# A change to a kernel

A Trainium2 kernel in raw Bass. Each change is traced through the code before it is run; then its result is given, and at the end why.

## The inputs

From the reference program:

~~~python
kernel_name = 'mk_adj_resnorm_d2_adj_r2_ad8b26'
_drawn_inputs = setup_inputs
def setup_inputs(seed: int=0):
    np.random.seed(seed)
    _w = jnp.asarray
    def _rec_inputs():
        import jax
        import jax.numpy as jnp
        _gk = jax.random.key(seed)
        x = -9.806e-05 + 1 * jax.random.normal(jax.random.fold_in(_gk, 1), (4096, 64), jnp.float32)
        _a = jax.random.bernoulli(jax.random.fold_in(_gk, 2), 0.000976562, (4096, 4096))
        _a = jnp.logical_or(_a, jnp.swapaxes(_a, -1, -2))
        _a = jnp.logical_or(_a, jnp.eye(4096, dtype=bool))
        adj = _a.astype(jnp.int32)
        return (x, adj)
    x, adj = _rec_inputs()
    def _L0_gnn_setup():
        import jax, jax.numpy as jnp
        import numpy as np
        ALPHA = 0.2
        NEG_BIG = -9000000000000000.0
        key = jax.random.key(seed)
        k1, k2, k3, k4, k5 = jax.random.split(key, 5)
        N, M, F_in, F_out = (4096, 4096, 64, 64)
        item_embs = jax.random.normal(k1, (N, F_in), dtype=jnp.float32)
        entity_embs = jax.random.normal(k2, (M, F_in), dtype=jnp.float32)
        adj = jax.random.randint(k3, (N, M), 0, 2, dtype=jnp.int32)
        W = jax.random.normal(k4, (F_in, F_out), dtype=jnp.float32)
        a = jax.random.normal(k5, (2 * F_out, 1), dtype=jnp.float32)
        return {'item_embs': item_embs, 'entity_embs': entity_embs, 'adj': adj, 'W': W, 'a': a}
    _L0_gnn_all = _L0_gnn_setup()
    _L0_gnn_in = {k: v for k, v in _L0_gnn_all.items() if k in ('entity_embs', 'W', 'a')}
    del _L0_gnn_all
    def _L1_gnn_setup():
        import jax, jax.numpy as jnp
        import numpy as np
        N = 6144
        IN_C = 64
        OUT_C = 64
        NEG_INF = -1000000000.0
        key = jax.random.key(seed)
        k1, k2, k3, k4 = jax.random.split(key, 4)
        x = jax.random.normal(k1, (N, IN_C), dtype=jnp.float32)
        edge_index = jax.random.randint(k2, (N, N), 0, 2, dtype=jnp.int32)
        weight_w = jax.random.normal(k3, (IN_C, OUT_C), dtype=jnp.float32) * (1.0 / np.sqrt(IN_C))
        weight_a = jax.random.normal(k4, (2 * OUT_C, 1), dtype=jnp.float32) * (1.0 / np.sqrt(OUT_C))
        bias = jnp.zeros((OUT_C,), dtype=jnp.float32)
        return {'x': x, 'edge_index': edge_index, 'weight_w': weight_w, 'weight_a': weight_a, 'bias': bias}
    _L1_gnn_all = _L1_gnn_setup()
    _L1_gnn_in = {k: v for k, v in _L1_gnn_all.items() if k in ('weight_w', 'weight_a', 'bias')}
    del _L1_gnn_all
    return {'x': x, 'adj': adj, 'L0_gnn_entity_embs': _L0_gnn_in['entity_embs'], 'L0_gnn_W': _L0_gnn_in['W'], 'L0_gnn_a': _L0_gnn_in['a'], 'L1_gnn_weight_w': _L1_gnn_in['weight_w'], 'L1_gnn_weight_a': _L1_gnn_in['weight_a'], 'L1_gnn_bias': _L1_gnn_in['bias']}
def setup_inputs(seed=0):
    import zlib
    import numpy as np
    out = dict(_drawn_inputs(seed))
    spreads = {'L1_gnn_bias': (0.0, 0.1)}
    factors = {}
    for name, (base, spread) in spreads.items():
        noise = np.random.default_rng([zlib.crc32(name.encode()), seed]).standard_normal(out[name].shape)
        drawn = base * np.exp(spread * noise) if base else spread * noise
        out[name] = jnp.asarray(drawn.astype(out[name].dtype))
    for name, factor in factors.items():
        out[name] = (out[name] * factor).astype(out[name].dtype)
    return out
~~~

## The kernel

This version passes the check below. Parts that the changes do not touch are left out, as marked.

~~~python
from contextlib import ExitStack
import concourse.bass as bass
from concourse import mybir
F32 = mybir.dt.float32
BF16 = mybir.dt.bfloat16
FP8 = mybir.dt.float8e4
I8 = mybir.dt.int8
I32 = mybir.dt.int32
ALU = mybir.AluOpType
ACT = mybir.ActivationFunctionType
AX = mybir.AxisListType
P = 128
ALPHAS = (0.2, 0.01)
LN_EPS = 1e-5
ONE_AS_INT8, HALF_AS_INT8 = 56.0, 48.0
MASK_MARGIN = 60.0
WIDTHS = ((4, 8, 8, 8, 4), (4, 8, 8, 8, 4))
SEEDS = ((29, 28, 28, 16, 26), (26, 18, 18, 10, 0))
def build(nc, x, adj, E, W0, a0, W1, a1, bias, out):
    N, F = x.shape
    F1 = F + 1
    G = 32
    JT = N // P
    chunks = [(l, sum(w[:c]), w[c]) for l, w in enumerate(WIDTHS) for c in range(len(w))]
    NCH = len(chunks)
    NC = len(WIDTHS[0])
    assert all(sum(w) == JT for w in WIDTHS)
    RT = max(max(w) for w in WIDTHS)
    CW = RT * P
    HALF = N // 2
    Q = 4
    QW = N // 2
    BY_ACT = (slice(0, 4), slice(4, 12, 2), slice(20, 28, 4))
    ACT_TILES = {rt for tiles in BY_ACT for rt in range(JT)[tiles]}
    AHEAD = 2 * (WIDTHS[0][0] + 1)
    SEED_AHEAD, NARROW_SEED_AHEAD = 2, 5
    LAG, NARROW_LAG = 2, 4
    SETUP_AT = 2
    SAVE_ACC, PROJECT, SAVE_O, TOTALS_W = 1, 3, 4, 5
    AFTER_WIDE = dict(reciprocal=7, elu=10, sums=13, squares=17, scores=22, rows=25)
    IN_LAST = dict(reciprocal=6, elu=9, sums=13, squares=17, scores=21, rows=23)
    IN_FIRST = dict(reciprocal=6, elu=8, sums=10, squares=13, scores=15, rows=17, maxima=19, second=21)
    IN_LAYER_1 = dict(reciprocal=7, sums=13, squares=18)
    BEHIND_FIRST = 2
    EARLY = (4, 5, 7, 8, 9, 10, 11, 12, 14, 15, 18, 19, 22, 24)
    GT = 4
    PB = 3
    ZB = 3
    AB = 3
    BANK = 512
    FIRSTS = (0, NC)
    LAST = NCH - 1
    KNOWN = JT - WIDTHS[0][-1]
    PART = WIDTHS[1][0]
    assert 2 * PART <= RT and PART // 2 * P <= 512 and max(w[0] for w in WIDTHS[1:]) == PART
    SPREAD = (NC - 2, NC - 1)
    u_scr = nc.dram_tensor("u_row_scratch", [N], BF16, kind="Internal").ap()
    s_scr = nc.dram_tensor("S_rows_scratch", [2, N], F32, kind="Internal").ap()
    with ExitStack() as ctx:
        def sb(name, shape, dt=F32):
            return ctx.enter_context(nc.sbuf_tensor(name, shape, dt))
        def sem(name):
            return ctx.enter_context(nc.semaphore(name))
        v = sb("v", [P, JT, N], FP8)
        v_bytes = v[:, :, :].bitcast(I8)
        adj_in = sb("adj_in", [P, AB, HALF], I32)
        u_row = sb("u_row", [P, N], BF16)
        S_row = sb("S_row", [P, 2, CW])
        PH = CW // 2 + 1
        Pm = sb("Pm", [P, 2 * PB * PH])
        VE = sb("VE", [P, JT, F])
        X = sb("X", [P, JT, F1])
        junk = sb("junk", [P, 2, QW], I8)
        D = sb("D", [P, 2, RT, P], BF16)
        identf = sb("identf", [P, P])
        identb = sb("identb", [P, P], BF16)
        o = sb("o", [P, RT, F1])
        tAB = sb("tAB", [P, RT * (F1 + F)])
        tA = tAB[:, 0:RT * F1].rearrange("p (r f) -> p r f", f=F1)
        tB = tAB[:, RT * F1:].rearrange("p (r f) -> p r f", f=F)
        acc_sums = tAB[:, 0:CW // 2]
        acc_dens = tAB[:, CW // 2:CW // 2 + 2 * P]
        wbc = sb("wbc", [P, 4, F])
        W1p = sb("W1p", [P, 2 * F1])
        W1_first = sb("W1_first", [P, F])
        pick = sb("pick", [P, 4])
        ones = sb("ones", [P, G])
        onesb = sb("onesb", [P, P], BF16)
        totW = sb("totW", [P, F1])
        t_col = sb("t_col", [P, JT])
        s_col = sb("s_col", [P, JT])
        S_col = sb("S_col", [P, 2, JT])
        tau_col = sb("tau_col", [P, 2, JT])
        ntau_col = sb("ntau_col", [P, 2, JT])
        ebias = sb("ebias", [P, 2, 2, JT])
        uS = sb("uS", [P, 2, JT])
        rowsU = sb("rowsU", [JT, P], BF16)
        rowsS = sb("rowsS", [JT, P])
        um = sb("um", [P, 2, RT, Q])
        um_known = sb("um_known", [P, PART])
        g_parts = sb("g_parts", [P, 2, PART], BF16)
        g_least = sb("g_least", [P, PART])
        part_weight = sb("part_weight", [P, 2 * PART])
        um8, T8, a8, A8, g8 = (sb(n, [P, RT]) for n in ("um8", "T8", "a8", "A8", "g8"))
        flag = sb("flag", [P, 2, RT])
        rden, tot1, mean, tot2, var, rstd, mhalf = (
            sb(n, [P, RT]) for n in ("rden", "tot1", "mean", "tot2", "var", "rstd", "mhalf"))
        u_unit = sb("u_unit", [P, JT])
# ... lines 109 to 125 left out
        SUMS = PART // 2 * P + 1
        assert all(w[0] == PART and 2 * w[0] <= RT for w in WIDTHS)
        totrep = tAB[F:2 * F, RT * (F1 + F) - 2 * P:]
        zps = ctx.enter_context(nc.psum_tensor("zps", [P, ZB, CW], F32))
        acc = ctx.enter_context(nc.psum_tensor("acc", [P, 2, BANK], F32))
# ... lines 131 to 146 left out
            sem(n) for n in ("ext_done", "ext_turned", "ext_diag_done", "ext_spread", "ebias_done"))
        uS_ready, uS_turned, rows_saved = sem("uS_ready"), sem("uS_turned"), sem("rows_saved")
        ones_set, totrep_saved = sem("ones_set"), sem("totrep_saved")
        totW_done, totW_saved = sem("totW_done"), sem("totW_saved")
        norm2_done, bound_done = sem("norm2_done"), sem("bound_done")
        parts_done, weights_done = sem("parts_done"), sem("weights_done")
        tanh_done, compared, max_done, D_ready = sem("tanh_done"), sem("compared"), sem("max_done"), sem("D_ready")
        turned, z_done, exp_done, pv_done = sem("turned"), sem("z_done"), sem("exp_done"), sem("pv_done")
        seed_done = sem("seed_done")
        acc_saved, proj_done, o_saved = sem("acc_saved"), sem("proj_done"), sem("o_saved")
        flag_added, rden_done, elu_in = sem("flag_added"), sem("rden_done"), sem("elu_in")
        negative_done, elu_done = sem("negative_done"), sem("elu_done")
        y_done, mean_done, sq_done, var_done = sem("y_done"), sem("mean_done"), sem("sq_done"), sem("var_done")
        rstd_done, new_done = sem("rstd_done"), sem("new_done")
        sprod_done, tprod_done = sem("sprod_done"), sem("tprod_done")
        dve_chain, pool_chain = sem("dve_chain"), sem("pool_chain")
        block = ctx.enter_context(nc.Block())
        def layer(C):
            return chunks[C][0]
        def at(what, C):
            table = IN_FIRST if C == NC else IN_LAYER_1 if layer(C) else IN_LAST if C == NC - 1 else AFTER_WIDE
            return table.get(what)
        def R(C):
            return chunks[C][2]
        def xcols(C):
            return slice(chunks[C][1], chunks[C][1] + chunks[C][2])
        def rows(C):
            return slice(chunks[C][1] * P, (chunks[C][1] + chunks[C][2]) * P)
        def written(event):
            return 32 * min(event, SPREAD[0]) + 16 * max(event - SPREAD[0], 0)
        def segments(C):
            if C == NC:
                first_spread = rows(SPREAD[0]).start
                ends = [0, first_spread // 2, first_spread, KNOWN * P, N]
            elif C == NC + 1:
                ends = [0, QW, KNOWN * P, N]
            else:
                ends = [0, QW, N]
            return [slice(a, b) for a, b in zip(ends, ends[1:])]
        users = []
        for C in range(NCH):
            for J in range(JT):
                if C - 1 in FIRSTS:
                    users += [("totals W", layer(C))] * (J == TOTALS_W)
                if C:
                    users += [("sums", C - 1)] * (J == PROJECT)
                    if J == at("rows", C):
                        users += [("rows", C - 1)] + [("u", C - 1)] * (C - 1 in SPREAD)
                users += [("step", JT * C + J)]
        users += [("sums", LAST)]
        def narrow(C):
            return R(C) * P <= BANK
        def one_bank(user):
            return user[0] == "step" and narrow(user[1] // JT)
        place, users_before = {}, {}
        bank_user, next_bank = [None] * (2 * ZB), 0
        for user in users:
            n = 1 if one_bank(user) else 2
            next_bank += next_bank % n
            banks = [b % (2 * ZB) for b in range(next_bank, next_bank + n)]
            place[user] = banks[0]
            users_before[user] = [u for u in dict.fromkeys(bank_user[b] for b in banks) if u]
            for b in banks:
                bank_user[b] = user
            next_bank += n
        def buf(what, number):
            return place[what, number] // 2
        def mask_of(k):
            b = place["step", k]
            return zps[:, b // 2, b % 2 * BANK:b % 2 * BANK + R(k // JT) * P]
        def wait_buf(eng, what, number):
            for before, m in users_before[what, number]:
                eng.wait_ge({"step": exp_done, "sums": o_saved, "rows": rows_saved,
                             "totals W": totW_saved, "u": u_saved}[before],
                            {"rows": m + 2, "u": JT // GT + m - SPREAD[0] + 1}.get(before, m + 1))
        Pm_at, Pm_step_before = [], []
        half_step, next_half = [-1] * (2 * PB), 0
        for k in range(JT * NCH):
            n = 1 if narrow(k // JT) else 2
            next_half += next_half % n
            halves = [h % (2 * PB) for h in range(next_half, next_half + n)]
            Pm_at.append(halves[0] * PH)
            Pm_step_before.append(max(half_step[h] for h in halves))
            for h in halves:
                half_step[h] = k
            next_half += n
        def Pm_of(k, first, cols):
            return Pm[:, Pm_at[k] + first:Pm_at[k] + first + cols]
        seeded_steps = set()
        for C in range(NCH):
            may = [k for k in range(JT * C, JT * (C + 1)) if users_before["step", k]
                   and all(what == "step" and m >= JT * C for what, m in users_before["step", k])]
            n = min(SEEDS[layer(C)][C - FIRSTS[layer(C)]], len(may))
            seeded_steps |= {k for i, k in enumerate(may) if (i + 1) * n // len(may) > i * n // len(may)}
        def seed_ahead(C):
            return NARROW_SEED_AHEAD if narrow(C) else SEED_AHEAD
        seeds_at = {}
        for k in sorted(seeded_steps):
            seeds_at.setdefault(max(users_before["step", k][-1][1] + 1, k - seed_ahead(k // JT)), []).append(k)
        def seeded(k):
            return k in seeded_steps
        def seeds(k):
            return sum(seeded(i) for i in range(k))
        def wait_v(eng, H):
            by_act = sum(h // 2 in ACT_TILES for h in range(H + 1))
            if H // 2 in ACT_TILES:
                eng.wait_ge(tanh_done, by_act)
            else:
                eng.wait_ge(compared, H + 1 - by_act)
        def wait_S(eng, C):
            if C < 2:
                eng.wait_ge(S_first_landed[C], 16)
            else:
                eng.wait_ge(S_landed[C % 2], 16 * (C // 2))
        def group_tiles(C):
            return 2 if R(C) > 4 else 1
        def diagonals_of(C):
            return C + 1 + (C > NC)
        def flags_of(C):
            return C + 1 + (C >= NC)
        def u_bank(g):
            return zps[:, g // 2 % ZB, g % 2 * BANK:(g % 2 + 1) * BANK]
        def stored(C):
            return 16 * (C - NC + 1)
        def halves_at(C, J):
            if C + 1 >= NC:
                return []
            first, end = max(AHEAD, 2 * chunks[C + 1][1]), 2 * (chunks[C + 1][1] + R(C + 1))
            return [h for h in range(first, end) if (h - first) * 27 // (end - first) == J]
        def pieces_at(C, J):
            nxt = C + 1
            if C == NC - 1:
                early = [(NC, r, q) for q in range(2) for r in range(R(NC))] + [(NC + 1, r, 0) for r in range(R(NC + 1))]
                late = [(NC, r, 2) for r in range(R(NC))]
                return [piece for piece, step in zip(early, EARLY) if step == J] + \
                       [piece for i, piece in enumerate(late) if at("rows", C) + 2 + i == J]
            if C == NC:
                n = R(nxt)
                open_ = [(nxt, r, 0) for r in range(len(EARLY) - 2 * R(NC), n)] + [(nxt, r, 1) for r in range(n)]
                return [piece for i, piece in enumerate(open_) if 1 + i * 18 // len(open_) == J] + \
                       [(NC, r, 3) for r in range(R(NC)) if at("maxima", C) + r // 2 == J] + \
                       [(nxt, r, 2) for r in range(n) if at("second", C) + 1 + r * 7 // n == J]
            if nxt == NCH:
                return []
            n = 2 * R(nxt)
            return [(nxt, i // 2, i % 2) for i in range(n) if i * 29 // n + 1 == J]
        EXT_T, EXT_S = (0, slice(0, 2)), (1, slice(2, 3))
        def ext_places(event):
            n, cols = event
            w = cols.stop - cols.start
            return w, acc[0:w, 0, 0:P], acc[:, 0, 2 * P + 4 * n:2 * P + 4 * n + w]
        def chain(eng, sem_, count):
            def link(ins):
                count[0] += 1
                ins.then_inc(sem_, 1)
                eng.wait_ge(sem_, count[0])
            return link
        @block.sync
        def _(sp):
            def load_half(H):
                if H >= AB:
                    wait_v(sp, H - AB)
                sp.dma_start(adj_in[:, H % AB, :], adj[H // 2 * P:(H // 2 + 1) * P, H % 2 * HALF:(H % 2 + 1) * HALF])\
                    .then_inc(adj_landed[H % AB], 16)
            def load_S(C):
                if C >= 2:
                    sp.wait_ge(z_done, JT * (C - 1) - seeds(JT * (C - 1)))
                    sp.wait_ge(seed_done, seeds(JT * (C - 1)))
                if layer(C):
                    sp.wait_ge(scr_written, written(C - NC + 1))
                sp.dma_start(S_row[:, C % 2, 0:R(C) * P], s_scr[layer(C):layer(C) + 1, rows(C)]
                             .broadcast_to([P, R(C) * P])).then_inc(S_landed[C % 2], 16)
            def store_rows(C):
                sp.wait_ge(rows_saved, C + 2)
                if C not in SPREAD:
                    sp.dma_start(u_scr[rows(C)].rearrange("(n m) -> n m", m=P), rowsU[0:R(C), :])\
                        .then_inc(scr_written, 16)
                sp.dma_start(s_scr[1, rows(C)].rearrange("(n m) -> n m", m=P), rowsS[0:R(C), :])\
                    .then_inc(scr_written, 16)
            def load_u(C):
                sp.dma_start(u_row[:, rows(C)], u_scr[rows(C)].rearrange("(one n) -> one n", one=1)
                             .broadcast_to([P, R(C) * P])).then_inc(u_landed[C], 16)
            def store_out(C):
                sp.wait_ge(new_done, C + 1)
                sp.dma_start(out[rows(C), :].rearrange("(r p) f -> p r f", p=P), tB[:, 0:R(C), :])\
                    .then_inc(out_written, 16)
            sp.dma_start(wraw[:, 0, :], W0).then_inc(w_loaded, 16)
            for k in range(2):
                sp.dma_start(acol[:, k:k + 1], a0[k * F:(k + 1) * F, :]).then_inc(w_loaded, 16)
# ... lines 336 to 362 left out
        def epilogue(eng, ns, link, C, sums=None, squares=None, inverse=None):
# ... lines 364 to 367 left out
            def per_row(t):
                return t.unsqueeze(2).broadcast_to(b3)
            def per_feature(t):
                return t.unsqueeze(1).broadcast_to(b3)
            eng.wait_ge(totW_saved, layer(C) + 1)
            eng.wait_ge(proj_done, C + 1)
            eng.wait_ge(D_ready, flags_of(C))
# ... lines 375 to 387 left out
            if C == 0:
                eng.wait_ge(x_loaded, 16)
            if layer(C) == 0:
                ns.tensor_tensor(tBf, h, xs, ALU.add).then_inc(elu_in, 1)
                eng.wait_ge(negative_done, C + 1)
# ... lines 393 to 395 left out
                ns.tensor_tensor(tBf, tBf, h, ALU.add).then_inc(y_done, 1)
            else:
                ns.tensor_tensor(tBf, h, xs, ALU.add).then_inc(y_done, 1)
            if C == LAST:
# ... lines 400 to 402 left out
            ns.tensor_tensor(tAf, tBf, tBf, ALU.mult).then_inc(sq_done, 1)
            (squares if C == LAST else inverse)(C)
            eng.wait_ge(rstd_done, C + 1)
            ns.tensor_tensor(xs if layer(C) == 0 else tBf, tBf, per_row(rstd[:, 0:n]), ALU.mult).then_inc(new_done, 1)
            if layer(C) == 0 and C not in SPREAD:
                eng.wait_ge(new_done, C + 1)
                ns.tensor_tensor(tAf, xs, per_feature(wbc[:, 2, :]), ALU.mult).then_inc(sprod_done, 1)
                ns.tensor_tensor(tBf, xs, per_feature(wbc[:, 3, :]), ALU.mult).then_inc(tprod_done, 1)
        def reciprocal(C):
            nc.vector.wait_ge(flag_added, C + 1)
            nc.vector.reciprocal(rden[:, 0:R(C)], o[:, 0:R(C), F]).then_inc(rden_done, 1)
        @block.gpsimd
        def _(pool):
# ... lines 416 to 432 left out
            def inverse(C):
                pool.wait_ge(var_done, C + 1)
                g.tensor_tensor(rstd[:, 0:R(C)], var[:, 0:R(C)], mhalf[:, 0:R(C)], ALU.pow).then_inc(rstd_done, 1)
# ... lines 436 to 452 left out
            for C in range(NCH):
# ... lines 454 to 456 left out
                if C == LAST:
                    inverse(C)
                else:
                    epilogue(pool, g, link, C, inverse=inverse)
        @block.scalar
        def _(act):
# ... lines 463 to 473 left out
            def convert(H):
                act.wait_ge(adj_landed[H % AB], 16 * (H // AB + 1))
                a.activation(v[:, H // 2, H % 2 * HALF:(H % 2 + 1) * HALF], adj_in[:, H % AB, :], ACT.Tanh,
                             bias=tanh_bias[:, :], scale=40.0, saturate=False).then_inc(tanh_done, 1)
            def save_rows(C):
                act.wait_ge(uS_turned, C + 2)
                if C:
                    act.wait_ge(scr_written, written(C))
                else:
                    act.wait_ge(S_first_written, 16)
                if C not in SPREAD:
                    a.activation(rowsU[0:R(C), :], zps[0:R(C), buf("rows", C), 0:P], ACT.Copy)
                a.activation(rowsS[0:R(C), :], zps[0:R(C), buf("rows", C), BANK:BANK + P], ACT.Copy)\
                    .then_inc(rows_saved, 1)
            def save_u(g, sl):
                act.wait_ge(uspread_done, g + 1)
                a.activation(u_row[:, sl], u_bank(g)[:, 0:sl.stop - sl.start], ACT.Copy).then_inc(u_saved, 1)
            def save_spread_u(C):
                act.wait_ge(uspread_done, JT // GT + C - SPREAD[0] + 1)
                act.wait_ge(max_done, 2 * JT)
                a.activation(u_row[:, rows(C)], zps[:, buf("u", C), 0:R(C) * P], ACT.Copy).then_inc(u_saved, 1)
            def weigh_parts():
                act.wait_ge(parts_done, 1)
                a.activation(part_weight[:, :], part_weight[:, :], ACT.Exp).then_inc(weights_done, 1)
            def save_totals(l):
                act.wait_ge(acc_saved, FIRSTS[l] + 1)
                for part in range(1 + l):
                    last = a.activation(totrep[:, part * P:(part + 1) * P],
                                        tAB[F:2 * F, (part + 1) * SUMS - 1:(part + 1) * SUMS].broadcast_to([F, P]),
                                        ACT.Copy)
                last.then_inc(totrep_saved, 1)
            def save_totals_W(l):
                act.wait_ge(totW_done, l + 1)
                if l:
                    act.wait_ge(flag_added, NC)
                a.activation(totW[:, 0:F], zps[:, buf("totals W", l), 0:F], ACT.Copy)\
                    .then_inc(totW_saved, 1)
            def save_acc(C):
# ... lines 512 to 517 left out
                if C == NC:
                    a.activation(tAB[:, 0:2 * SUMS].rearrange("p (part i) -> p part i", part=2), acc[:, :, 0:SUMS],
                                 ACT.Copy).then_inc(acc_saved, 1)
                    return
                cols = SUMS if C == 0 else w
                sums = a.activation(acc_sums[:, 0:cols], acc[:, 0, 0:cols], ACT.Copy)
                if layer(C):
                    sums.then_inc(acc_saved, 1)
                    return
# ... lines 527 to 529 left out
            def save_o(C):
# ... lines 531 to 536 left out
                if C == NC:
# ... lines 538 to 543 left out
                    return
                if layer(C):
                    for s in range(2):
                        last = a.activation(o[:, s * h:(s + 1) * h, :], z[:, 0:h * 2 * P]
# ... lines 548 to 556 left out
            def elu_exp(C):
                act.wait_ge(elu_in, C + 1)
                a.activation(tA[:, 0:R(C), 0:F], tB[:, 0:R(C), :], ACT.Relu, scale=-1.0).then_inc(negative_done, 1)
                act.wait_ge(negative_done, C + 1)
                a.activation(o[:, 0:R(C), 0:F], tA[:, 0:R(C), 0:F], ACT.Exp, scale=-1.0).then_inc(elu_done, 1)
# ... lines 562 to 568 left out
            for C in range(NCH):
                act.wait_ge(ebias_done, 3 + 3 * (C >= NC) + 3 * (C > NC))
                wait_S(act, C)
                for J in range(JT):
                    k = JT * C + J
                    if C:
# ... lines 575 to 578 left out
                        if J == at("elu", C):
                            elu_exp(C - 1)
                        if layer(C - 1) == 0 and J == at("rows", C) + 1:
                            save_rows(C - 1)
                            if C - 1 in SPREAD:
                                save_spread_u(C - 1)
                    if C - 1 in FIRSTS and J == PROJECT:
                        save_totals(layer(C))
                    if C - 1 in FIRSTS and J == TOTALS_W + 1:
                        save_totals_W(layer(C))
                    if C == NC and J == KNOWN - seed_ahead(C):
                        act.wait_ge(ebias_done, 9)
                    if C == NC and J == KNOWN:
                        weigh_parts()
                    for H in halves_at(C, J):
                        if H // 2 in ACT_TILES:
                            convert(H)
                    for n in seeds_at.get(k, []):
                        wait_buf(act, "step", n)
                        a.activation(mask_of(n), S_row[:, C % 2, 0:R(C) * P], ACT.Relu,
                                     bias=ntau_col[:, layer(C), n % JT:n % JT + 1]).then_inc(seed_done, 1)
                    if seeded(k):
                        act.wait_ge(turned, k + 1)
                    else:
                        act.wait_ge(z_done, k + 1 - seeds(k))
                    if Pm_step_before[k] >= 0:
                        act.wait_ge(pv_done, Pm_step_before[k] + 1)
                    a.activation(Pm_of(k, 0, R(C) * P), mask_of(k), ACT.Exp,
                                 bias=ebias[:, layer(C), int(seeded(k)), J:J + 1])\
                        .then_inc(exp_done, 1)
            save_acc(LAST)
            save_o(LAST)
        @block.vector
        def _(dve):
# ... lines 613 to 634 left out
            def ext_out(event):
                n, cols = event
                if cols.start == 0:
                    link(d.tensor_reduce(ext[:, 0:1], t_col[:, :], AX.X, ALU.max))
                    link(d.tensor_reduce(ext[:, 1:2], t_col[:, :], AX.X, ALU.min))
                if cols.stop == 3:
                    link(d.tensor_reduce(ext[:, 2:3], s_col[:, :], AX.X, ALU.min))
                negated = slice(max(cols.start, 1), cols.stop)
                d.tensor_scalar(ext[:, negated], ext[:, negated], -1.0, None, ALU.mult).then_inc(ext_done, 1)
            def ext_max(event):
                n, cols = event
                w, turned_ext, spread = ext_places(event)
                dve.wait_ge(ext_turned, n + 1)
                link(d.tensor_reduce(ext_row[0:w, :], turned_ext, AX.X, ALU.max))
                d.tensor_scalar(ext_diag[0:w, 0:w], identf[0:w, 0:w], ext_row[0:w, 0:1], None, ALU.mult)\
                    .then_inc(ext_diag_done, 1)
            def ext_in(event):
                n, cols = event
                w, turned_ext, spread = ext_places(event)
                dve.wait_ge(ext_spread, n + 1)
                link(d.tensor_copy(g3[:, cols], spread))
            def t_scalars(l, g):
                link(d.tensor_scalar(tmin[:, l:l + 1], g[1], -1.0, None, ALU.mult))
                link(d.tensor_tensor(halfR[:, l:l + 1], g[0], g[1], ALU.add))
                link(d.tensor_scalar(halfR[:, l:l + 1], halfR[:, l:l + 1], 0.5, MASK_MARGIN, ALU.mult, ALU.add))
            def s_scalars(l, g):
                al = ALPHAS[l]
                link(d.tensor_scalar(Alo1[:, :], g[2], -(1.0 - al), None, ALU.mult))
                link(d.scalar_tensor_tensor(Alo2[:, :], g[0], -al, Alo1[:, :], ALU.mult, ALU.add))
                link(d.scalar_tensor_tensor(Alo[:, :], g[0], -1.0, Alo2[:, :], ALU.mult, ALU.min))
                link(d.tensor_tensor(K[:, l:l + 1], Alo[:, :], halfR[:, l:l + 1], ALU.subtract))
            def t_columns(l, cols):
                al = ALPHAS[l]
                link(d.tensor_scalar(tau_col[:, l, cols], t_col[:, cols], 1.0 - al, None, ALU.mult))
                d.tensor_scalar(ntau_col[:, l, cols], t_col[:, cols], al - 1.0, None, ALU.mult).then_inc(ebias_done, 1)
            def s_columns(l, cols):
                al = ALPHAS[l]
                link(d.tensor_scalar(S_col[:, l, cols], s_col[:, cols], -(1.0 - al), None, ALU.mult))
                d.tensor_scalar(ebias[:, l, 0, cols], t_col[:, cols], al, K[:, l:l + 1], ALU.mult, ALU.add)\
                    .then_inc(ebias_done, 1)
                d.tensor_scalar(ebias[:, l, 1, cols], t_col[:, cols], K[:, l:l + 1], None, ALU.add)\
                    .then_inc(ebias_done, 1)
            def norms():
                link(d.tensor_tensor(wsq, wbc[:, 2:4, :], wbc[:, 2:4, :], ALU.mult))
                link(d.tensor_reduce(norm2[:, :], wsq, AX.X, ALU.add))
                d.tensor_scalar(norm2[:, :], norm2[:, :], 1.01 * F, 1.0, ALU.mult, ALU.add).then_inc(norm2_done, 1)
            def bounds():
                dve.wait_ge(bound_done, 1)
                g = bound[:, 1:2], bound[:, 1:2], bound[:, 0:1]
                link(d.tensor_scalar(uoff[:, 1:2], bound[:, 1:2], 1.0, None, ALU.add))
                t_scalars(1, g)
                s_scalars(1, g)
            def compare(H):
                dve.wait_ge(adj_landed[H % AB], 16 * (H // AB + 1))
                d.tensor_scalar(v[:, H // 2, H % 2 * HALF:(H % 2 + 1) * HALF], adj_in[:, H % AB, :], 0.0, 0.5,
                                ALU.is_gt, ALU.subtract, saturate=False).then_inc(compared, 1)
            maxima = [0]
            def row_max(C, r, q):
# ... lines 693 to 695 left out
                cols = segments(C)[q]
                if layer(C) == 0:
                    wait_v(dve, 2 * rt + q)
                if C == 0:
                    dve.wait_ge(u_saved, (q + 1) * QW // (GT * P))
                if C in (NC, NC + 1):
                    for c in range(NC):
                        if cols.start < rows(c).stop and rows(c).start < cols.stop:
                            if c in SPREAD:
                                dve.wait_ge(u_saved, JT // GT + c - SPREAD[0] + 1)
                            else:
                                dve.wait_ge(u_landed[c], 16)
                if at >= 2:
                    dve.wait_ge(max_done, at - 1)
                d.tensor_tensor_reduce(out=junk[:, at % 2, 0:cols.stop - cols.start],
                                       in0=v_bytes[:, rt, cols], in1=u_row[:, cols], scale=1.0, scalar=-3.0e38,
                                       op0=ALU.mult, op1=ALU.max, accum_out=um[:, C % 2, r, q:q + 1])\
                    .then_inc(max_done, 1)
            def row_terms(C, qs):
                l, xc, n = layer(C), xcols(C), R(C)
                al = ALPHAS[l]
                um8_, T_, a_, A_, g_ = (b[:, 0:n] for b in (um8, T8, a8, A8, g8))
                dve.wait_ge(max_done, maxima[0])
                link(d.tensor_reduce(um8_, um[:, C % 2, 0:n, qs], AX.X, ALU.max))
                link(d.tensor_tensor(T_, um8_, u_unit[:, xc], ALU.mult))
                link(d.tensor_scalar(T_, T_, uoff[:, l:l + 1], tmin[:, l:l + 1], ALU.subtract, ALU.max))
                link(d.scalar_tensor_tensor(a_, T_, -al, S_col[:, l, xc], ALU.mult, ALU.subtract))
                link(d.scalar_tensor_tensor(A_, T_, -1.0, a_, ALU.mult, ALU.min))
                link(d.scalar_tensor_tensor(g_, A_, K[:, l:l + 1], g_unit[:, xc], ALU.subtract, ALU.mult))
            def write_diagonals(C, first):
                for r in range(R(C)):
                    last = d.tensor_scalar(D[:, C % 2, first + r, :], identb[:, :], g8[:, r:r + 1], None, ALU.mult)
                last.then_inc(D_ready, 1)
            def write_flags(C, um8_):
                if C >= 2:
                    dve.wait_ge(flag_added, C - 1)
                link(d.tensor_scalar(flag[:, C % 2, 0:R(C)], um8_, 0.0, 1.0, ALU.is_lt, ALU.mult))
            def diagonals(C):
                row_terms(C, slice(0, len(segments(C)) - (C == NC)))
                if C >= 2:
                    dve.wait_ge(turned, JT * (C - 1))
                if C - 2 in SPREAD:
                    dve.wait_ge(uspread_done, JT // GT + C - 2 - SPREAD[0] + 1)
                if C == NC:
                    link(d.tensor_copy(um_known[:, :], um8[:, 0:PART]))
                    d.tensor_copy(g_parts[:, 0, :], g8[:, 0:PART])
                else:
                    write_flags(C, um8[:, 0:R(C)])
                write_diagonals(C, 0)
            def second_diagonals():
                row_terms(NC, slice(len(segments(NC)) - 1, len(segments(NC))))
                write_diagonals(NC, PART)
                link(d.tensor_copy(g_parts[:, 1, :], g8[:, 0:PART]))
                link(d.tensor_tensor(um_known[:, :], um_known[:, :], um8[:, 0:PART], ALU.max))
                write_flags(NC, um_known[:, :])
                link(d.tensor_tensor(g_least[:, :], g_parts[:, 0, :], g_parts[:, 1, :], ALU.min))
                for part in range(2):
                    last = d.tensor_tensor(part_weight[:, part * PART:(part + 1) * PART], g_least[:, :],
                                           g_parts[:, part, :], ALU.subtract)
                last.then_inc(parts_done, 1)
            def u_diagonals(C):
                n = R(C)
                dve.wait_ge(turned, JT * (C + 1))
                dve.wait_ge(uS_ready, C + 2)
                d.tensor_tensor(D[:, C % 2, 0:n, :], identb[:, :].unsqueeze(1).broadcast_to([P, n, P]),
                                uS[:, 0, 0:n].unsqueeze(2).broadcast_to([P, n, P]), ALU.mult).then_inc(udiag_done, 1)
            def sums(C):
                dve.wait_ge(y_done, C + 1)
                link(d.tensor_reduce(tot1[:, 0:R(C)], tB[:, 0:R(C), :], AX.X, ALU.add))
                d.tensor_scalar(mean[:, 0:R(C)], tot1[:, 0:R(C)], -1.0 / F, None, ALU.mult).then_inc(mean_done, 1)
            def squares(C):
                dve.wait_ge(sq_done, C + 1)
                link(d.tensor_reduce(tot2[:, 0:R(C)], tA[:, 0:R(C), 0:F], AX.X, ALU.add))
                d.tensor_scalar(var[:, 0:R(C)], tot2[:, 0:R(C)], 1.0 / F, LN_EPS, ALU.mult, ALU.add)\
                    .then_inc(var_done, 1)
# ... lines 771 to 788 left out
            ext_in(EXT_T)
            link(d.tensor_scalar(uoff[:, 0:1], g3[:, 1:2], 1.0, None, ALU.add))
            d.tensor_scalar(uS[:, 0, :], t_col[:, :], uoff[:, 0:1], None, ALU.add).then_inc(uT_ready, 1)
            dve.wait_ge(uT_turned, 1)
            d.tensor_copy(rowsU[:, :], acc[0:JT, 1, 3 * P:4 * P]).then_inc(uT_saved, 1)
            extremes = g3[:, 0:1], g3[:, 1:2], g3[:, 2:3]
            t_scalars(0, extremes)
            t_columns(0, slice(0, JT))
            dve.wait_ge(x_loaded, 16)
            link(d.tensor_tensor(xprod, X[:, :, 0:F], wbc[:, 0, :].unsqueeze(1).broadcast_to([P, JT, F]), ALU.mult))
            link(d.tensor_reduce(s_col[:, :], xprod, AX.X, ALU.add))
            d.tensor_scalar(uS[:, 1, :], s_col[:, :], -(1.0 - ALPHAS[0]), None, ALU.mult).then_inc(uS_ready, 1)
            ext_out(EXT_S)
            dve.wait_ge(memsets, 11)
            for n in range(2 * R(0)):
                if n == 1:
                    dve.wait_ge(uS_turned, 1)
                    d.tensor_copy(rowsS[:, :], acc[0:JT, 1, 0:P]).then_inc(rows_saved, 1)
                    ext_max(EXT_S)
                if n == 2:
                    ext_in(EXT_S)
                    s_scalars(0, extremes)
                    s_columns(0, slice(0, JT))
                row_max(0, n // 2, n % 2)
            diagonals(0)
            for C in range(NCH):
                wait_S(dve, C)
                nxt = C + 1
                for J in range(JT):
                    k = JT * C + J
                    if C:
                        if J == at("reciprocal", C) + BEHIND_FIRST * (C - 1 in FIRSTS):
                            reciprocal(C - 1)
                        if J == at("sums", C):
                            sums(C - 1)
                        if J == at("squares", C):
                            squares(C - 1)
                        if J == at("scores", C):
                            scores(C - 1)
                            if C - 1 in SPREAD:
                                cols = slice(0 if C == NC - 1 else KNOWN, xcols(C - 1).stop)
                                u_diagonals(C - 1)
                                t_columns(1, cols)
                                s_columns(1, cols)
                    elif J == 8:
                        norms()
                    elif J == 14:
                        bounds()
                    if not seeded(k):
                        dve.wait_ge(turned, k + 1)
                        z = mask_of(k)
                        d.scalar_tensor_tensor(z, S_row[:, C % 2, 0:R(C) * P], tau_col[:, layer(C), J:J + 1], z,
                                               ALU.max, ALU.add).then_inc(z_done, 1)
                    for H in halves_at(C, J):
                        if H // 2 not in ACT_TILES:
                            compare(H)
                    if C == NC and J == at("second", C):
                        second_diagonals()
                    for piece in pieces_at(C, J):
                        row_max(*piece)
                    if J == JT - 2 and nxt < NCH:
                        diagonals(nxt)
            epilogue(dve, d, link, LAST, sums, squares)
        @block.tensor
        def _(pe):
            t = nc.tensor
            pe.wait_ge(w_loaded, 96)
            pe.wait_ge(ident_done, 2)
            for l in range(2):
                last = t.transpose(zps[0:F, l, 0:F], wraw[:, l, :], identf[0:F, 0:F])
            last.then_inc(wT_turned, 1)
            pe.wait_ge(arep_done, 4)
            pe.wait_ge(wT_saved, 1)
            for k in range(4):
                last = t.matmul(zps[:, 1, BANK + k * F:BANK + (k + 1) * F], arep[:, k, :], wT[:, k // 2, :],
                                start=True, stop=True)
            last.then_inc(wbc_done, 1)
            def turn_rows(C):
                pe.wait_ge(uS_ready, C + 2)
                wait_buf(pe, "rows", C)
                z, n = buf("rows", C), R(C)
                if C not in SPREAD:
                    t.transpose(zps[0:n, z, 0:P], uS[:, 0, 0:n], identf[:, :])
                t.transpose(zps[0:n, z, BANK:BANK + P], uS[:, 1, 0:n], identf[:, :]).then_inc(uS_turned, 1)
            def spread_u_rows(g):
                if g >= 2 * ZB:
                    pe.wait_ge(u_saved, g - 2 * ZB + 1)
                for i in range(GT):
                    n = g * GT + i
                    last = t.matmul(u_bank(g)[:, i * P:(i + 1) * P], identb[0:JT, n:n + 1].broadcast_to([JT, P]),
                                    rowsU[:, :], start=True, stop=True)
                last.then_inc(uspread_done, 1)
            def spread_u(C):
                pe.wait_ge(udiag_done, C - SPREAD[0] + 1)
                wait_buf(pe, "u", C)
                for r in range(0, R(C), GT):
                    last = t.matmul(zps[:, buf("u", C), r * P:(r + GT) * P], onesb[:, :],
                                    D[:, C % 2, r:r + GT, :].rearrange("p n m -> p (n m)"), start=True, stop=True)
                last.then_inc(uspread_done, 1)
            def turn_ext(event):
                n, cols = event
                w, turned_ext, spread = ext_places(event)
                pe.wait_ge(ext_done, n + 1)
                t.transpose(turned_ext, ext[:, cols], identf[:, :]).then_inc(ext_turned, 1)
            def spread_ext(event):
                n, cols = event
                w, turned_ext, spread = ext_places(event)
                pe.wait_ge(ext_diag_done, n + 1)
                t.matmul(spread, ones[0:w, 0:1].broadcast_to([w, P]), ext_diag[0:w, 0:w], start=True, stop=True)\
                    .then_inc(ext_spread, 1)
            def totals_W(l):
                pe.wait_ge(totrep_saved, l + 1)
                wait_buf(pe, "totals W", l)
                if l:
                    pe.wait_ge(W1p_done, 2)
                for part in range(1 + l):
                    last = t.matmul(zps[:, buf("totals W", l), 0:F], totrep[:, part * P:(part + 1) * P],
                                    (identf[F:2 * F, F:2 * F], W1p[F:2 * F, F1:F1 + F])[l],
                                    start=part == 0, stop=part == l)
                last.then_inc(totW_done, 1)
            def project(C):
                pe.wait_ge(acc_saved, C + 1)
                wait_buf(pe, "sums", C)
                z = buf("sums", C)
                if layer(C):
                    pe.wait_ge(W1p_done, 2)
                    for r in range(R(C) // 2 * (1 + (C == NC))):
                        at = r * P + int(C == NC and r >= PART // 2)
                        last = t.matmul(zps[:, z, r * 2 * P:r * 2 * P + 2 * F1], tAB[:, at:at + P],
                                        W1p[:, :], start=True, stop=True)
                    last.then_inc(proj_done, 1)
                    return
                for r in range(R(C) // 2):
                    t.matmul(zps[:, z, r * P:(r + 1) * P], acc_sums[:, r * P:(r + 1) * P],
                             identf[:, :], start=True, stop=True)
                n, groups = group_tiles(C), R(C) // group_tiles(C)
                for r in range(n):
                    last = t.matmul(zps[:, z, BANK + r * 4:BANK + r * 4 + groups],
                                    acc_dens[0:groups * G, r * P:(r + 1) * P], pick[0:groups * G, 0:groups],
                                    start=True, stop=True)
                last.then_inc(proj_done, 1)
            def product(k):
                C, J = k // JT, k % JT
                if J == 0:
                    if C == 0:
                        pe.wait_ge(rows_saved, 1)
                    else:
                        pe.wait_ge(acc_saved, C)
                pe.wait_ge(exp_done, k + 1)
                V, w = (VE[:, J, :], X[:, J, 1:F1])[layer(C)], R(C) // 2 * P
                second = C == NC and J >= KNOWN
                first, end = J == KNOWN * second, J == JT - 1 or (C == NC and J == KNOWN - 1)
                if C in FIRSTS and J == 0:
                    pe.wait_ge(ones_set, layer(C) + 1)
                for s in range(2):
                    cols = SUMS if C in FIRSTS else w
                    for f in range(0, F, G):
                        last = t.matmul(acc[s * F + f:s * F + f + G, int(second), 0:cols], V[:, f:f + G],
                                        Pm_of(k, s * w, cols), start=first, stop=end)
                if layer(C):
                    last.then_inc(pv_done, 1)
                    return
                w = group_tiles(C) * P
                for q in range(R(C) * P // w):
                    last = t.matmul(acc[q * G:(q + 1) * G, 1, 0:w], ones[:, :],
                                    Pm_of(k, q * w, w), start=first, stop=end)
                last.then_inc(pv_done, 1)
            def last_product(C, J, of):
                if narrow(C) and of == C:
                    return JT * C + J - (NARROW_LAG if J % 2 else JT)
                return JT * C + J - LAG
            pe.wait_ge(memsets, 12)
            turn_ext(EXT_T)
            spread_ext(EXT_T)
            pe.wait_ge(uT_ready, 1)
            t.transpose(acc[0:JT, 1, 3 * P:4 * P], uS[:, 0, 0:JT], identf[:, :]).then_inc(uT_turned, 1)
            pe.wait_ge(uT_saved, 1)
            pe.wait_ge(wbc_saved, 1)
            for g in range(JT // GT):
                spread_u_rows(g)
            pe.wait_ge(uS_ready, 1)
# ... lines 970 to 975 left out
            for C in range(NCH):
                pe.wait_ge(D_ready, diagonals_of(C))
                for J in range(JT):
                    k = JT * C + J
                    if C - 1 in FIRSTS and J == TOTALS_W:
                        totals_W(layer(C))
                    if C:
                        if J == PROJECT:
                            project(C - 1)
                        if J == at("rows", C):
                            turn_rows(C - 1)
                            if C - 1 in SPREAD:
                                spread_u(C - 1)
                    second = C == NC and J >= KNOWN
                    if second and J == KNOWN:
                        pe.wait_ge(D_ready, diagonals_of(C) + 1)
                    if seeded(k):
                        pe.wait_ge(seed_done, seeds(k) + 1)
                    else:
                        wait_buf(pe, "step", k)
                    mask = mask_of(k)
                    for r in range(R(C)):
                        last = t.matmul(mask[:, r * P:(r + 1) * P],
                                        v[:, chunks[C][1] + r, J * P:(J + 1) * P], D[:, C % 2, PART * second + r, :],
                                        start=(r * P % BANK == 0 and not seeded(k)), stop=True,
                                        skip_group_check=True)
                    last.then_inc(turned, 1)
                    while next_product <= last_product(C, J, next_product // JT):
# ... lines 1004 to 1008 left out
_INS = ["x", "adj", "L0_gnn_entity_embs", "L0_gnn_W", "L0_gnn_a", "L1_gnn_weight_w", "L1_gnn_weight_a", "L1_gnn_bias"]
def kernel(**inputs):
# ... lines 1011 to 1015 left out
    for name in _INS:
        a = _np.ascontiguousarray(inputs[name])
        arrays[f"in_{name}"] = a
        args.append(nc.dram_tensor(f"in_{name}", a.shape, mybir.dt.from_np(a.dtype), kind="ExternalInput").ap())
    out = nc.dram_tensor("out", inputs["x"].shape, F32, kind="ExternalOutput").ap()
# ... lines 1021 to 1024 left out
~~~

## The check

Each version is built for the chip and then run in the instruction-level simulator with its race detector on. The run must end, and the outputs must be finite and agree with the reference within bounds. A version can fail by a data race, a semaphore race, a deadlock, NaN or inf, wrong values, a read of memory that it has not written, or a refusal by the build. The simulator fills memory that was never written with NaN and refuses most reads of bytes that still belong to an earlier tile. The race detector takes semaphore waits and drains, with what follows from them, as order. Queue order serves between TensorE's matmuls and transposes, except in the row-tile case below; on another engine it does not order a compute instruction's write after an earlier compute instruction's read, whatever the distance. It also counts as data races, when nothing orders them, two engines on one PSUM bank and 32-partition quadrant, reads included; two matmuls from different row tiles of one tiling mode into one bank and quadrant; and two Pool instructions in which different Q7 cores both read or both write the same 16 partitions, the cores being counted from each operand's start partition. A wait on an engine's compute instruction covers its earlier compute instructions. Most reads of SBUF or PSUM bytes last written under another tensor's name are refused, padding included.

## Change 1, to the kernel above

~~~diff
--- before.py
+++ after.py
@@ -15,7 +15,7 @@
 ONE_AS_INT8, HALF_AS_INT8 = 56.0, 48.0
 MASK_MARGIN = 60.0
 WIDTHS = ((4, 8, 8, 8, 4), (4, 8, 8, 8, 4))
-SEEDS = ((29, 28, 28, 16, 26), (26, 18, 18, 10, 0))
+SEEDS = ((29, 28, 28, 16, 24), (26, 18, 18, 10, 0))
 def build(nc, x, adj, E, W0, a0, W1, a1, bias, out):
     N, F = x.shape
     F1 = F + 1
@@ -234,15 +234,18 @@
             return Pm[:, Pm_at[k] + first:Pm_at[k] + first + cols]
         seeded_steps = set()
         for C in range(NCH):
-            may = [k for k in range(JT * C, JT * (C + 1)) if users_before["step", k]
-                   and all(what == "step" and m >= JT * C for what, m in users_before["step", k])]
+            first = JT * C if layer(C) or not narrow(C) else 0
+            may = [k for k in range(JT * C + 2 * (first < JT * C), JT * (C + 1)) if (users_before["step", k] or C == 0)
+                   and all(what == "step" and m >= first for what, m in users_before["step", k])]
             n = min(SEEDS[layer(C)][C - FIRSTS[layer(C)]], len(may))
             seeded_steps |= {k for i, k in enumerate(may) if (i + 1) * n // len(may) > i * n // len(may)}
         def seed_ahead(C):
             return NARROW_SEED_AHEAD if narrow(C) else SEED_AHEAD
         seeds_at = {}
         for k in sorted(seeded_steps):
-            seeds_at.setdefault(max(users_before["step", k][-1][1] + 1, k - seed_ahead(k // JT)), []).append(k)
+            C, J = k // JT, k % JT
+            free = max((m + 1 for what, m in users_before["step", k]), default=0)
+            seeds_at.setdefault(max(JT * C, free, k - min(seed_ahead(C), J // 2 + 1)), []).append(k)
         def seeded(k):
             return k in seeded_steps
         def seeds(k):
@@ -876,7 +879,7 @@
                 for i in range(GT):
                     n = g * GT + i
                     last = t.matmul(u_bank(g)[:, i * P:(i + 1) * P], identb[0:JT, n:n + 1].broadcast_to([JT, P]),
-                                    rowsU[:, :], start=True, stop=True)
+                                    rowsU[:, :], start=i == 0, stop=True, skip_group_check=True)
                 last.then_inc(uspread_done, 1)
             def spread_u(C):
                 pe.wait_ge(udiag_done, C - SPREAD[0] + 1)
~~~

### Trace

1. The diff, hunk by hunk.
 - `SEEDS[0][4]` goes 26 → 24 (chunk C=4: narrow, layer 0).
 - `may`: for narrow layer-0 chunks (C=0 and C=4) `first` becomes 0. C=0 admits steps with no previous bank user. C=4 starts at J=2 and admits steps whose bank was last used by a C=3 step.
 - `seeds_at`: the ACT step that issues a seed becomes `max(JT*C, free, k - min(seed_ahead(C), J // 2 + 1))`. This touches zps banks, `seed_done` and `exp_done`.
 - `spread_u_rows`: `start=i == 0`, with `skip_group_check=True`, on `u_bank(g)`.

2. `spread_u_rows`. Are columns P.. of the bank still right? The i=0 matmul clears the whole bank's bits and sets columns 0–127. Matmuls i=1..3 find clear bits and overwrite, as the Trainium skill's PSUM page states for matmuls without `first_mm`. Afterwards all 512 columns have set bits on all four quadrants. g=0..7 covers banks 0–5, then 0 and 1 again, so each of the six banks ends fully set. That is what a seeded first use needs, since its mask matmuls run with start false. Values are right and seeding works.

3. C=0 selection. `may` is all 32 steps and n=29. The unseeded indices are i=0 (29//32=0), i=10 (290//32 = 319//32 = 9) and i=21 (609//32 = 638//32 = 19). So k=0, 10 and 21 stay on DVE. Issue points: k=1 and 2 at 0, k=3 and 4 at 1, k=5 and 6 at 2, k=7 and 8 at 3, k=9 at 4, k=11 at 6. They never decrease, so `seed_done` counts match step order here.

4. Is the C=0 seed write ordered after ACT's own `save_u` reads of the same banks? `wait_buf` yields no wait for k=1..5, and ACT queue order does not count. DVE's `row_max(0,0,1)` waits `u_saved` ≥ 2·2048//512 = 8. `s_columns` at n=2 comes after it and brings `ebias_done` to 3. ACT opens C=0 with `act.wait_ge(ebias_done, 3 ...)`. That chain covers all eight `save_u` reads, and `ntau_col[:, 0]` as well, and `wait_S` covers `S_row`. Closed.

5. Bank placement up to C=4. C=0 uses 32 single banks, so next_bank=32. C=1 has 35 two-bank users (32 steps, sums, rows, totals W); C=2 and C=3 have 34 each. 103·2=206, so C=4 begins at 238, and 238 % 6 = 4. The last C=3 steps: k=125 on banks 4,5; k=126 on 0,1; k=127 on 2,3.
 C=4: J0 bank 4, J1 bank 5, J2 bank 0 (number 240). At J3 "sums" needs an even number: 241 → 242, banks 2,3, so bank 1 is skipped. Then J3 bank 4, J4 bank 5, J5 bank 0, J6 bank 1, J7 and J8 banks 2,3, J9 bank 4.

6. `may` for C=4. Predecessors: J2 ← step 126; J3 ← 128; J4 ← 129; J5 ← 130; J6 ← 126 (bank 1 was skipped); J7 and J8 ← sums, excluded; J9..J22 ← steps. At J23, rows takes banks 0,1 and u takes 2,3; J23 and J24 land on banks 4,5 ← steps; J25..J28 follow rows or u and are excluded; J29..J31 ← steps. The count is 5+14+2+3 = 24, and n=min(24,24), so every one is seeded, J2..J6 included.

7. Issue points at the start of C=4:
 - k=130 (J2): max(128, 127, 130−2) = 128.
 - k=131 (J3): free 129, 131−2=129 → 129.
 - k=132 (J4): free 130, 132−3=129 → 130.
 - k=133 (J5): free 131, 133−3=130 → 131.
 - k=134 (J6): free 127, 134−min(5,4)=130 → 130.
 So `seeds_at[130]` = [132, 134] and `seeds_at[131]` = [133]. Seed 134 is issued before seed 133.

8. Does the PE wait still identify seed 133? PE uses `pe.wait_ge(seed_done, seeds(k) + 1)`. Let s = seeds(132). ACT's increments: seed 132 gives s+1, seed 134 gives s+2, seed 133 gives s+3. For k=133 PE waits for s+2, which seed 134 supplies. On ACT, after seed 134, come the exp of step 130 (reading bank 0) and only then seed 133 (writing bank 0, after `wait_buf` on `exp_done` ≥ 131).
 PE's seeded branch has no `wait_buf`, so its four matmuls into bank 0 for k=133 are ordered neither after exp(130)'s read nor after seed 133's write.

9. Could another PE wait cover it? `product(k)` waits `exp_done` ≥ k+1. `last_product` for C=4's own steps gives 127 at J=3 and 100 at J=4, and for C=3's steps the products end at 127. At J=5 it reaches 129, but that loop stands after the k=133 matmuls, and 129 is below 130 anyway. `project(3)` at J3 waits `acc_saved` for chunk 3, and `wait_buf` for sums waits on step 127's exp and earlier. `turned` is incremented by PE itself. The body of the product loop is left out, but `last_product` bounds it. Nothing orders exp(130) or seed 133 before the k=133 matmuls.

10. Consequence: TensorE writes bank 0, all quadrants, while ACT reads it for step 130 and later writes it for step 133. ACT can then overwrite the turned scores. For k=134 PE waits s+3, which is safe. Is this a semaphore race instead? All `seed_done` increments come from ACT in one fixed order, so the wait is met by a definite increment, only the wrong one. The unordered accesses are to data.

11. The remaining places. Wide chunks have J≥3 in `may`, so `J // 2 + 1` ≥ 2 leaves `seed_ahead` intact. In C=5 the seed for J=28 keeps lead 5, so the `ebias_done` 9 wait at J=23 still precedes it. `load_S` counts seeds through `seeds()`, which stays consistent at chunk ends. There is no waiting cycle: seed 133 needs only exp(130), which needs turned(130).

12. Weighing: C=0 closes. The swap of seeds 133 and 134 in C=4 is fixed at build time, and the missing order exists on every schedule. The detector should report the unordered PE matmul against ACT's read or seed write in zps bank 0 before wrong values could be compared. The forecast is a data race.

Verdict before the run: it fails with a data race (chance of passing: 4 in 100).

### Result

The version failed with a data race.

~~~text
PsumBankConflict: PSUM bank conflict (core 0): PE WRITE(zps) and the earlier Activation READ(zps) both use PSUM bank 0, partitions 0-31, and nothing orders them: the earlier instruction is Activation instruction #301 and engine PE is only synchronized with Activation instructions through #300.
Prior Instruction I-1227 : ACT Activation wait:S[pv_done]>=127 out=[dt.float32@Pm_set+2052:[[3078, 128], [1, 512]]] in=[dt.float32@zps_set:[[3072, 128], [1, 512]], dt.float32@ebias_set+34:[[128, 128], [1, 1]], 1, 0] func=ActivationFunctionType.Exp  update:S[exp_done]++1
Current Instruction I-5719 :  PE Matmult wait:S[seed_done]>=103 out=[dt.float32@zps_set:[[3072, 128], [1, 128]]] in=[dt.bfloat16@D_set:[[2048, 128], [1, 128]], dt.float8e4@v_set+115328:[[131072, 128], [1, 128]]] start_tensor_calc=False stop_tensor_calc=True tile_size=(128, 128) tile_position=(0, 0) 
~~~

## Trying a fix

Steps 7 and 8 found it: `ebias_set+34` marks the prior Exp as k=130, `v_set+115328` the matmul as k=133, whose `seed_done>=103` seed 134 satisfies first. The repair must make `seeds_at` keys never decrease, because PE counts seeds in step order.

~~~diff
--- before.py
+++ after.py
@@ -242,9 +242,10 @@
         def seed_ahead(C):
             return NARROW_SEED_AHEAD if narrow(C) else SEED_AHEAD
-        seeds_at = {}
+        seeds_at, issue = {}, 0
         for k in sorted(seeded_steps):
             C, J = k // JT, k % JT
             free = max((m + 1 for what, m in users_before["step", k]), default=0)
-            seeds_at.setdefault(max(JT * C, free, k - min(seed_ahead(C), J // 2 + 1)), []).append(k)
+            issue = max(issue, JT * C, free, k - min(seed_ahead(C), J // 2 + 1))
+            seeds_at.setdefault(issue, []).append(k)
         def seeded(k):
             return k in seeded_steps
~~~

Seed 134 moves to step 131, behind seed 133, so `seeds(k) + 1` names the right increment everywhere. A carried key never passes its own k, and it stays inside its chunk, so each seed still precedes its exp. No wait cycle appears: seed 133 needs only exp 130. C=5 keys already rise. The remaining risk is a later fault in chunk 4 or layer 1 that this stop hid, through code left out; it looks small. Chance of passing: 88 in 100.

The patched version passed the check.

The run confirms that keys which never fall leave no conflict in the simulator; the patched version was not run on a chip. This cures the fault: seed 133 again raises the count that its matmuls await, after its own wait on the exp of step 130. It gives up one step of lead, since seed 134 moves from 130 to 131. The chunk 0 seeds and the `start=i == 0` line stay, but no run tested them alone.

## Why change 1 failed

A wait on a running count names a particular seed only if ACT issues the seeds in step order. The new selection in chunk 4 let a step free since chunk 3 be issued before a step freed inside the chunk. The old `may` left step 134 out, because its bank's last user lies before chunk 4, and so kept the order.

A chip is exposed too: by the Trainium skill's PSUM page, a TensorE write and a ScalarE read on one bank and quadrant at once collide, and a late seed can overwrite the turned scores.

The trace in hindsight. The forecast was right. The deciding steps that hold are 7 and 8: the issue points 131 for step 133 and 130 for step 134, then the wait met by seed 134. Step 9 noted the omitted product loop, but bounded it by the printed `last_product`, and the message agrees that no order came from there. The patched version, which keeps the chunk 0 seeds and `start=i == 0`, agrees with steps 2 to 4 in the simulator.

To carry over. When a change alters which steps are issued early, or how early, and the consumer waits on a running count, list the issue points in the order in which the consumer counts the steps and check that they never decrease, especially where a skipped bank lets a later step become free before an earlier one.
